# A change to a kernel

A Trainium2 kernel in raw Bass. Each change is traced through the code before it is run; then its result is given, and at the end why.

## The inputs

From the reference program:

~~~python
kernel_name = 'mk_perceiver_d4_seqx_r8_4cad73'
~~~

The reference program's inputs, by name, type and shape:

~~~text
x: float32 [4, 128, 128]
ctx_1024: float32 [4, 2048, 128]
mask_SxS2_bk1: bool [128, 2048]
L0_xattn_Wq: float32 [128, 128]
L0_xattn_bq: float32 [128]
L0_xattn_Wk: float32 [128, 128]
L0_xattn_bk: float32 [128]
L0_xattn_Wv: float32 [128, 128]
L0_xattn_bv: float32 [128]
L0_xattn_Wo: float32 [128, 128]
L0_xattn_bo: float32 [128]
L0_attn_ln_g: float32 [128]
L0_attn_ln_b: float32 [128]
L0_attn_w1_w: float32 [128, 128]
L0_attn_w1_b: float32 [128]
L0_attn_v1_w: float32 [128, 128]
L0_attn_v1_b: float32 [128]
L0_attn_w2_w: float32 [128, 128]
L0_attn_w2_b: float32 [128]
L0_attn_conv_w: float32 [128, 1, 3]
L0_attn_A_log: float32 [128, 16]
L0_attn_D_skip: float32 [128]
L0_attn_W_dt: float32 [128, 128]
L0_attn_b_dt: float32 [128]
L0_attn_W_B: float32 [128, 16]
L0_attn_W_C: float32 [128, 16]
L0_ffn_Wg: float32 [128, 8]
L0_ffn_W1: float32 [8, 128, 512]
L0_ffn_b1: float32 [8, 512]
L0_ffn_W2: float32 [8, 512, 128]
L0_ffn_b2: float32 [8, 128]
L1_xattn_Wq: float32 [128, 128]
L1_xattn_Wk: float32 [128, 128]
L1_xattn_Wv: float32 [128, 128]
L1_xattn_wq_h: float32 [128, 8]
L1_xattn_bq_h: float32 [8]
L1_xattn_wk_h: float32 [128, 8]
L1_xattn_bk_h: float32 [8]
L1_xattn_wv_h: float32 [128, 8]
L1_xattn_bv_h: float32 [8]
L1_xattn_Wo: float32 [128, 128]
L1_attn_Wqkv: float32 [128, 384]
L1_attn_bqkv: float32 [384]
L1_attn_Wproj: float32 [128, 128]
L1_attn_bproj: float32 [128]
L1_ffn_W_base: float32 [128, 128]
L1_ffn_b_base: float32 [128]
L1_ffn_W_enc: float32 [8, 128, 32]
L1_ffn_b_enc: float32 [8, 32]
L1_ffn_W_dec: float32 [8, 32, 128]
L1_ffn_b_dec: float32 [8, 128]
L1_ffn_W_down: float32 [8, 128, 64]
L1_ffn_b_down: float32 [8, 64]
L1_ffn_W_up: float32 [8, 64, 128]
L1_ffn_b_up: float32 [8, 128]
L1_ffn_connected_idx: int32 [8]
L2_xattn_Wq: float32 [128, 128]
L2_xattn_bq: float32 [128]
L2_xattn_Wk: float32 [128, 128]
L2_xattn_bk: float32 [128]
L2_xattn_Wv: float32 [128, 128]
L2_xattn_bv: float32 [128]
L2_attn_W_in: float32 [128, 128]
L2_attn_b_in: float32 [128]
L2_attn_B_mat: float32 [128, 16]
L2_attn_C_mat: float32 [16, 128]
L2_attn_W_B: float32 [128, 128]
L2_attn_b_B: float32 [128]
L2_attn_W_D: float32 [128, 128]
L2_attn_b_D: float32 [128]
L2_attn_W_out: float32 [128, 128]
L2_attn_b_out: float32 [128]
L2_attn_W_ig: float32 [128, 16]
L2_attn_b_ig: float32 [16]
L2_attn_W_fg: float32 [128, 16]
L2_attn_b_fg: float32 [16]
L2_attn_gamma: float32 [128]
L2_attn_beta: float32 [128]
L2_ffn_gate_w: float32 [16, 128]
L2_ffn_w1: float32 [16, 128, 512]
L2_ffn_w2: float32 [16, 512, 128]
L3_xattn_g_norm: float32 [128]
L3_xattn_null_kv: float32 [2, 64]
L3_xattn_Wq: float32 [128, 1024]
L3_xattn_Wkv: float32 [128, 2048]
L3_xattn_q_scale: float32 [64]
L3_xattn_k_scale: float32 [64]
L3_xattn_Wout: float32 [1024, 128]
L3_xattn_g_out: float32 [128]
L3_attn_Wq: float32 [128, 128]
L3_attn_Wk: float32 [128, 128]
L3_attn_Wv: float32 [128, 128]
L3_attn_Wfc: float32 [128, 128]
L3_attn_bfc: float32 [128]
L3_attn_gamma: float32 [128]
L3_attn_beta: float32 [128]
L3_ffn_input_ids: int32 [2, 64]
L3_ffn_gate_w: float32 [16, 128]
L3_ffn_gate_b: float32 [16]
L3_ffn_w13: float32 [16, 128, 128]
L3_ffn_w2: float32 [16, 128, 64]
L3_ffn_w13_s: float32 [128, 128]
L3_ffn_w2_s: float32 [128, 64]
~~~

## The kernel

This version passes the check below. Parts that the changes do not touch are left out, as marked.

~~~python
from contextlib import ExitStack
import concourse.bass as bass
import concourse.mybir as mybir
import numpy as np
F32 = mybir.dt.float32
I32 = mybir.dt.int32
U8 = mybir.dt.uint8
ALU = mybir.AluOpType
ACT = mybir.ActivationFunctionType
AX = mybir.AxisListType
P = 128
B = 4
T = B * P
S = 2048
NK = B * S
H = 16
HD = P // H
DH = 64
# ... lines 19 to 29 left out
    def sends(self, signal):
        self.made[signal] = self.made.get(signal, 0) + 1
        return 1
    def sent(self, signal):
        return self.made[signal]
    def due(self, signal, n=1, lag=0):
        self.seen[signal] = self.seen.get(signal, 0) + n
        value = self.seen[signal] - lag
        if isinstance(value, int) and value <= 0:
            return None
        return value * 16 if signal.startswith("dma_") else value
# ... lines 41 to 60 left out
def build(nc, d, cols, rows):
    with ExitStack() as ctx:
# ... lines 63 to 65 left out
        def sem(name):
            if name not in made:
                made[name] = ctx.enter_context(nc.semaphore(name))
            return made[name]
# ... lines 70 to 90 left out
        WK = sb("WK", [P, H * DH])
# ... lines 92 to 96 left out
        PSUM = ctx.enter_context(nc.psum_tensor("PSUM", [P, 8, 512], F32))
        WC = CK[:, :, :].rearrange("p a b -> p (a b)")[:, 0:n_c]
        SPENT = WB[:, cols["l0a_w1"][1]:cols["l2f_WgT"][1]]
        SPARE = CK[:, :, :].rearrange("p a b -> p (a b)")[:, n_c:]
        def w(name, rows_=P):
            part, at, n = cols[name]
            return {"a": WA, "b": WB, "c": WC}[part][0:rows_, at:at + n]
# ... lines 104 to 106 left out
        def bank(k, rows_=P):
            return PSUM[0:rows_, k, :]
# ... lines 109 to 116 left out
        PE = Engine(nc.tensor)
        AC = Engine(nc.scalar)
        DV = Engine(nc.vector)
        PO = Engine(nc.gpsimd)
        mm, tp = nc.tensor.matmul, nc.tensor.transpose
        act, ve = nc.scalar.activation, nc.vector
# ... lines 123 to 181 left out
        SHALF = SM[:, 112:128].rearrange("p (b j) -> p b j", b=B)
        BUP = SM[:, 136:140]
        OHT = SM[:, 512:1024]
        def PICKT_(b):
            return OHT[0:NA, b * P:(b + 1) * P]
        XP, XB, BX, IG, FG, HR, YT, YV = (ARENA[:, k * 512:(k + 1) * 512] for k in range(8))
        QSC = ARENA[:, 0:4096].rearrange("p (c n) -> p c n", c=8)
        KG = ARENA[:, 4096:12288].rearrange("p (g c n) -> p g c n", g=2, c=8)
        PR = ARENA[:, 12288:16384].rearrange("p (k n) -> p k n", k=2)
        VT = ARENA[:, 16384:18432].rearrange("p (k n) -> p k n", k=2)
        QN = ARENA[:, 12288:16384].rearrange("p (b n) -> p b n", b=B)
        Q2 = ARENA[:, 16384:18432].rearrange("p (k n) -> p k n", k=2)
        LS = (SPARE[:, 0:2048], SPARE[:, 2048:4096])
        L9INV, OT8 = W8[:, 0:1024], W8[:, 1024:2048]
        PN = SPENT[:, 0:2048]
        KEEP_T = [KEYS[:, 0, :], KEYS[:, 1, :], W8[:, 512:1024], W8[:, 1024:1536]]
        KSQ = [W8[:, 1536:2048], HT[:, :], QT[:, :], OT[:, :], HN[:, :, :].rearrange("p b f -> p (b f)"),
               ACC[:, :, :].rearrange("p b f -> p (b f)")]
        NRM = TMP
        SCR, NKH, QSS = (SPENT[:, k:k + 64] for k in (4096, 4160, 4224))
        NSS, TOP, LOW, SHIFT, SCRC, NKC = (SPENT[:, k:k + 1] for k in range(4416, 4422))
        OAT = ACC
        GROUPS = NK // 512
        TILES = NK // P
        N8, SLOTS = 16, 16 * CAPACITY
        HALF = SLOTS // 2
        PAIRS8 = N8 // 2
        PW = 2 * FC * CAPACITY
        E8 = [ARENA[:, 14336 + e * NW:14336 + (e + 1) * NW] if e < 4 else
              ARENA[:, 4096 + (e - 4) * NW:4096 + (e - 3) * NW] if e < 14 else
              W8[:, (e - 14) * NW:(e - 13) * NW] for e in range(N8)]
        PLACED = SPARE[:, 0:B * SLOTS]
        PLACED_T = ARENA[0:CAPACITY, 0:4 * T].rearrange("p (k n) -> p k n", k=4)
        HID8 = SPARE[:, 2560:2560 + PAIRS8 * PW]
        XD = ARENA[:, 2048:2048 + SLOTS]
        OS = ARENA[0:CAPACITY, 2688:2688 + 4 * P].rearrange("p (k n) -> p k n", k=2)
        KT3 = KS[:, 0:512]
        V3 = ARENA[:, 0:512].rearrange("p (b f) -> p b f", b=B)
        HP = ARENA[:, 0:1024].rearrange("p (k n) -> p k n", k=2)
        TG = ARENA[:, 1024:2048].rearrange("p (k n) -> p k n", k=2)
        PAIRS = 9
        E11 = ARENA[:, 2048:2048 + PAIRS * 3 * P].rearrange("p (k n) -> p k n", k=PAIRS)
        PICK2 = ARENA[0:16, 2048 + PAIRS * 3 * P:2048 + PAIRS * 3 * P + 16 * DH]
        def key_plan(n0):
            plan, n, added = [], n0, n0 // 4
            for g in range(16):
                first, second = (3, 2) if g < 8 else (2, 2) if g < 14 else (0, 0)
                halves = list(range(added, n // 4))
                halves = halves[:2 - added % 2]
                turns = [h // 2 for h in (plan[-1][2] if plan else []) if h % 2]
                plan.append((list(range(n, n + first)), list(range(n + first, n + first + second)), halves, turns))
                added, n = added + len(halves), n + first + second
            assert added == n // 4 and not plan[-1][2]
            return plan
        work_v, work_o = {}, {}
        turns = [0]
        def turn_of(table, at):
            table[at] = turns[0] % 2
            turns[0] += 1
        OUT_AT = 7
        turn_of(work_v, 0)
        turn_of(work_v, 1)
        for t in range(TILES):
            if t > OUT_AT and t % KEY_TILES == OUT_AT:
                turn_of(work_o, t // KEY_TILES - 1)
# ... lines 247 to 253 stand in the diff
            def load(dst, src, signal):
                sync.dma_start(dst, src).then_inc(sem(signal), 16)
            load(X[:, :, :], d["x"], "dma_x")
            load(WA[:, :], d["wa"], "dma_wa")
            for c in range(B):
                load(CT[:, c * S:(c + 1) * S], d["ctxT"][:, c * S:(c + 1) * S], "dma_ctx%d" % c)
            load(WK[:, :], d["wk"], "dma_wk")
            nc.sync.wait_ge(sem("dma_ctx3"), SP.due("dma_ctx3"))
            load(ROWS[:, :], d["rows"].broadcast_to([P, d["rows"].shape[1]]), "dma_rows")
            load(WB[:, :], d["wb"], "dma_wb")
            load(MASK8[:, :], d["mask"], "dma_mask")
            load(IDX[:, :], d["idx"].broadcast_to([P, 8]), "dma_idx")
            load(CK[:, :, :].rearrange("p a b -> p (a b)"), d["l0f_experts"], "dma_experts")
            def keep_keys(n0):
                for n in range(n0, n0 + 64):
                    nc.sync.wait_ge(sem("keys_kept"), n + 1)
                    sync.dma_start(d["keys"][n // 8, :, (n % 8) * 512:(n % 8 + 1) * 512], KEEP_T[n % 4])\
                        .then_inc(sem("dma_keys%d" % (n % 4)), 16)
            keep_keys(0)
            nc.sync.wait_ge(sem("x_ready"), SP.due("x_ready", n=3))
            load(CK[:, :, :], d["ctxk"], "dma_ck")
            keep_keys(64)
            nc.sync.wait_ge(sem("x_ready"), SP.due("x_ready", n=2))
            load(W8[:, :], d["l2f_experts"][:, 14 * NW:16 * NW], "dma_moe8_early")
            load(ARENA[:, 14336:14336 + 4 * NW], d["l2f_experts"][:, 0:4 * NW], "dma_moe8_early")
            nc.sync.wait_ge(sem("x_ready"), SP.due("x_ready", n=2))
            load(ARENA[:, 4096:4096 + 4 * NW], d["l2f_experts"][:, 4 * NW:8 * NW], "dma_moe8")
            load(ARENA[:, 4096 + 4 * NW:4096 + 10 * NW], d["l2f_experts"][:, 8 * NW:14 * NW], "dma_moe8_late")
            load(WC, d["wc"], "dma_wc")
            nc.sync.wait_ge(sem("x_ready"), SP.due("x_ready", n=2))
            for k in range(4):
                nc.sync.wait_ge(sem("dma_keys%d" % k), 16 * 32)
            for g in range(GROUPS):
                if g >= 2:
                    nc.sync.wait_ge(sem("l3x_scores"), 8 * (g - 1))
                sync.dma_start(KG[:, g % 2, :, :].rearrange("p c n -> p (c n)"), d["keys"][g]).then_inc(sem("dma_keys_back%d" % (g % 2)), 16)
            nc.sync.wait_ge(sem("x_ready"), SP.due("x_ready"))
            load(ARENA[:, 2048:2048 + d["l3f_experts"].shape[1]], d["l3f_experts"], "dma_experts")
            sync.wait_ge(sem("x_ready"), 12)
            sync.dma_start(d["out"], X[:, :, :]).then_inc(sem("out_written"), 16)
            sync.wait_ge(sem("out_written"), 16)
        @block.gpsimd
        def _(gpsimd):
            def norm_pool():
                nc.gpsimd.wait_ge(sem("variance"), PO.due("variance"))
                nc.gpsimd.tensor_tensor(RSTD[:, :], VE[:, :], MHALF[:, :], ALU.pow).then_inc(sem("rstd"), PO.sends("rstd"))
            nc.gpsimd.memset(MHALF[:, :], -0.5).then_inc(sem("halves"), PO.sends("halves"))
            nc.gpsimd.wait_ge(sem("halves"), 1)
            norm_pool()
            def key_squares(n0):
                for n in range(n0, n0 + 64):
                    nc.gpsimd.wait_ge(sem("keys_kept"), n + 1)
                    if n >= 6:
                        nc.gpsimd.wait_ge(sem("key_squares_added"), (n - 6) // 4 + 1)
                    nc.gpsimd.tensor_tensor(KSQ[n % 6], KEEP_T[n % 4], KEEP_T[n % 4], ALU.mult)\
                        .then_inc(sem("key_squares"), PO.sends("key_squares"))
            key_squares(0)
            nc.gpsimd.wait_ge(sem("x_ready"), PO.due("x_ready"))
            nc.gpsimd.memset(CB[:, :, 0:P + 2:P + 1], 0.0).then_inc(sem("l0a_pads"), PO.sends("l0a_pads"))
            norm_pool()
            norm_pool()
            for half in range(2):
                nc.gpsimd.wait_ge(sem("l0a_decay"), PO.due("l0a_decay"))
                cut = DA.rearrange("p (n t) -> p n t", t=P)[:, :, 0:1]
                nc.gpsimd.memset(cut, 0.0).then_inc(sem("l0a_decay_cut"), PO.sends("l0a_decay_cut"))
# ... lines 319 to 331 left out
            for t in range(TILES - 1):
# ... lines 333 to 336 left out
                nc.gpsimd.tensor_tensor(LS[b % 2], LS[b % 2], PR[:, t % 2, :], ALU.add)\
# ... lines 338 to 344 left out
        def _(scalar):
# ... lines 346 to 426 left out
            for half in range(2):
                if half:
                    nc.scalar.wait_ge(sem("l0a_scan"), AC.due("l0a_scan"))
                for n in range(8):
                    last = act(DA[:, n * 512:(n + 1) * 512], DT, ACT.Exp, scale=ANEG[:, half * 8 + n:half * 8 + n + 1])
# ... lines 432 to 536 left out
            def probs(t, half):
                nc.scalar.wait_ge(sem("l3x_scores_taken"), AC.due("l3x_scores_taken", n=2))
                p = PR[:, t % 2, half * 1024:(half + 1) * 1024]
# ... lines 540 to 549 left out
            for t in range(TILES):
                if t and t % KEY_TILES == 0:
                    nc.scalar.wait_ge(sem("l3x_values"), t)
                    nc.scalar.wait_ge(sem("l3x_out_kept"), t // KEY_TILES - 1)
                    act(OT8, PSUM[:, 6:8, :].rearrange("p c n -> p (c n)"), ACT.Copy).then_inc(sem("l3x_o_kept"), AC.sends("l3x_o_kept"))
                if t + 1 < TILES:
# ... lines 556 to 558 left out
                if t and t % KEY_TILES == 0:
                    nc.scalar.wait_ge(sem("l3x_l"), t // KEY_TILES)
                    act(L9INV, PSUM[:, 0:2, :].rearrange("p c n -> p (c n)"), ACT.Copy).then_inc(sem("l3x_l_kept"), AC.sends("l3x_l_kept"))
            nc.scalar.wait_ge(sem("l3x_values"), TILES)
            nc.scalar.wait_ge(sem("l3x_out_kept"), B - 1)
            act(OT8, PSUM[:, 6:8, :].rearrange("p c n -> p (c n)"), ACT.Copy).then_inc(sem("l3x_o_kept"), AC.sends("l3x_o_kept"))
# ... lines 565 to 588 left out
        def _(vector):
# ... lines 590 to 592 left out
                last.then_inc(sem("dve_step"), DV.sends("dve_step"))
                nc.vector.wait_ge(sem("dve_step"), DV.sent("dve_step"))
                for b in range(B):
                    last = ve.bn_aggr(MV[:, b, :], ST[:, b, :])
                last.then_inc(sem("dve_step"), DV.sends("dve_step"))
                nc.vector.wait_ge(sem("dve_step"), DV.sent("dve_step"))
# ... lines 599 to 609 left out
                last.then_inc(sem("dve_step"), DV.sends("dve_step"))
                nc.vector.wait_ge(sem("dve_step"), DV.sent("dve_step"))
                for b in range(B):
                    last = ve.bn_aggr(MV[:, b, :], ST[:, b, :])
                last.then_inc(sem("dve_step"), DV.sends("dve_step"))
                nc.vector.wait_ge(sem("dve_step"), DV.sent("dve_step"))
                ve.tensor_scalar(VE[:, :], MV[:, :, 1], EPS, None, ALU.add).then_inc(sem("variance"), DV.sends("variance"))
                nc.vector.wait_ge(sem("rstd"), DV.due("rstd"))
                ve.tensor_copy(RFIRST[:, :], RSTD[:, :]).then_inc(sem("dve_step"), DV.sends("dve_step"))
                nc.vector.wait_ge(sem("dve_step"), DV.sent("dve_step"))
                ve.tensor_tensor(VE[:, :], MV[:, :, 1], RFIRST[:, :], ALU.mult).then_inc(sem("dve_step"), DV.sends("dve_step"))
                nc.vector.wait_ge(sem("dve_step"), DV.sent("dve_step"))
                ve.tensor_tensor(VE[:, :], VE[:, :], RFIRST[:, :], ALU.mult).then_inc(sem("dve_step"), DV.sends("dve_step"))
                nc.vector.wait_ge(sem("dve_step"), DV.sent("dve_step"))
                ve.tensor_scalar(VE[:, :], VE[:, :], EPS, None, ALU.add).then_inc(sem("variance"), DV.sends("variance"))
                nc.vector.wait_ge(sem("rstd"), DV.due("rstd"))
                ve.tensor_tensor(RFIRST[:, :], RFIRST[:, :], RSTD[:, :], ALU.mult).then_inc(sem("dve_step"), DV.sends("dve_step"))
                nc.vector.wait_ge(sem("dve_step"), DV.sent("dve_step"))
# ... lines 628 to 633 left out
                ve.tensor_tensor(X[:, :, :], X[:, :, :], over(bias_row, B), ALU.add).then_inc(sem("dve_step"), DV.sends("dve_step"))
                nc.vector.wait_ge(sem("dve_step"), DV.sent("dve_step"))
# ... lines 636 to 639 left out
            def core_dve(groups, causal=None):
# ... lines 641 to 650 left out
                        ve.tensor_tensor(sx, s, over(causal, 4), ALU.add).then_inc(sem("dve_step"), DV.sends("dve_step"))
                        nc.vector.wait_ge(sem("dve_step"), DV.sent("dve_step"))
                        ve.tensor_reduce(MX[:, g % 2, :], sx, AX.X, ALU.max).then_inc(sem("dve_step"), DV.sends("dve_step"))
                        nc.vector.wait_ge(sem("dve_step"), DV.sent("dve_step"))
# ... lines 655 to 657 left out
                        ve.tensor_reduce(MX[:, g % 2, :], s, AX.X, ALU.max).then_inc(sem("dve_step"), DV.sends("dve_step"))
                        nc.vector.wait_ge(sem("dve_step"), DV.sent("dve_step"))
# ... lines 660 to 672 left out
                ve.reciprocal(L_INV[:, 0:4 * groups], L_SUM[:, 0:4 * groups]).then_inc(sem("dve_step"), DV.sends("dve_step"))
                nc.vector.wait_ge(sem("dve_step"), DV.sent("dve_step"))
# ... lines 675 to 704 left out
                .then_inc(sem("dve_step"), DV.sends("dve_step"))
            nc.vector.wait_ge(sem("dve_step"), DV.sent("dve_step"))
            ve.scalar_tensor_tensor(out=conv, in0=CB[:, :, 1:P + 1], scalar=w("l0a_conv")[:, 1:2], in1=conv,
                                    op0=ALU.mult, op1=ALU.add).then_inc(sem("dve_step"), DV.sends("dve_step"))
            nc.vector.wait_ge(sem("dve_step"), DV.sent("dve_step"))
# ... lines 710 to 720 left out
                .then_inc(sem("dve_step"), DV.sends("dve_step"))
            nc.vector.wait_ge(sem("dve_step"), DV.sent("dve_step"))
# ... lines 723 to 726 left out
                .then_inc(sem("dve_step"), DV.sends("dve_step"))
            nc.vector.wait_ge(sem("dve_step"), DV.sent("dve_step"))
# ... lines 729 to 735 left out
            ve.tensor_tensor(DTU, DT, U, ALU.mult).then_inc(sem("dve_step"), DV.sends("dve_step"))
            nc.vector.wait_ge(sem("dve_step"), DV.sent("dve_step"))
            for half in range(2):
                for n in range(8):
                    nc.vector.wait_ge(sem("l0a_bc"), DV.due("l0a_bc"))
                    if half:
                        nc.vector.wait_ge(sem("l0a_added"), DV.due("l0a_added"))
                    ve.tensor_tensor(DBU[:, n * 512:(n + 1) * 512], bank(SPREAD_BANKS[(n + half * 16) % 6]), DTU, ALU.mult)\
# ... lines 744 to 748 left out
                for n in range(8):
                    nc.vector.wait_ge(sem("l0a_bc"), DV.due("l0a_bc"))
                    ve.tensor_tensor(DBU[:, n * 512:(n + 1) * 512], HS[:, n * 512:(n + 1) * 512],
                                     bank(SPREAD_BANKS[(n + 8 + half * 16) % 6]), ALU.mult)\
# ... lines 753 to 755 left out
                .then_inc(sem("dve_step"), DV.sends("dve_step"))
            nc.vector.wait_ge(sem("dve_step"), DV.sent("dve_step"))
# ... lines 758 to 763 left out
            ve.tensor_copy(LG[:, 0:32], PSUM[:, 5, 0:32]).then_inc(sem("dve_step"), DV.sends("dve_step"))
            nc.vector.wait_ge(sem("dve_step"), DV.sent("dve_step"))
# ... lines 766 to 769 left out
            last.then_inc(sem("dve_step"), DV.sends("dve_step"))
            nc.vector.wait_ge(sem("dve_step"), DV.sent("dve_step"))
# ... lines 772 to 775 left out
                .then_inc(sem("dve_step"), DV.sends("dve_step"))
            nc.vector.wait_ge(sem("dve_step"), DV.sent("dve_step"))
            nc.vector.wait_ge(sem("gate_exp"), DV.due("gate_exp"))
            ve.tensor_tensor(gx, gx, lg, ALU.mult).then_inc(sem("dve_step"), DV.sends("dve_step"))
            nc.vector.wait_ge(sem("dve_step"), DV.sent("dve_step"))
            ve.tensor_reduce(GS, gx, AX.X, ALU.add).then_inc(sem("dve_step"), DV.sends("dve_step"))
            nc.vector.wait_ge(sem("dve_step"), DV.sent("dve_step"))
            ve.reciprocal(GS, GS).then_inc(sem("dve_step"), DV.sends("dve_step"))
            nc.vector.wait_ge(sem("dve_step"), DV.sent("dve_step"))
# ... lines 785 to 787 left out
            ve.memset(EACC[:, :, :], 0.0).then_inc(sem("dve_step"), DV.sends("dve_step"))
            nc.vector.wait_ge(sem("dve_step"), DV.sent("dve_step"))
# ... lines 790 to 792 left out
                    ve.tensor_tensor(X[:, :, :], X[:, :, :], bank4(7), ALU.add).then_inc(sem("dve_step"), DV.sends("dve_step"))
                    nc.vector.wait_ge(sem("dve_step"), DV.sent("dve_step"))
# ... lines 795 to 804 left out
            ve.tensor_copy(NEG, MASK8[:, :]).then_inc(sem("dve_step"), DV.sends("dve_step"))
            nc.vector.wait_ge(sem("dve_step"), DV.sent("dve_step"))
            ve.tensor_scalar(KEEP, NEG, -1.0, 1.0, ALU.mult, ALU.add).then_inc(sem("dve_step"), DV.sends("dve_step"))
            nc.vector.wait_ge(sem("dve_step"), DV.sent("dve_step"))
            ve.tensor_scalar(NEG, NEG, MASKED, None, ALU.mult).then_inc(sem("dve_step"), DV.sends("dve_step"))
# ... lines 810 to 829 left out
            ve.reciprocal(LINV, LSUM).then_inc(sem("dve_step"), DV.sends("dve_step"))
# ... lines 831 to 933 left out
            ve.reciprocal(LINV, LSUM).then_inc(sem("dve_step"), DV.sends("dve_step"))
# ... lines 935 to 972 left out
            def block9_scales_dve():
# ... lines 974 to 993 left out
                nc.vector.wait_ge(sem("dve_step"), DV.sent("dve_step"))
                ve.tensor_reduce(NSS, NKH, AX.X, ALU.add).then_inc(sem("dve_step"), DV.sends("dve_step"))
                nc.vector.wait_ge(sem("dve_step"), DV.sent("dve_step"))
                ve.tensor_scalar(NSS, NSS, 1e-24, None, ALU.max).then_inc(sem("l3x_null_square"), DV.sends("l3x_null_square"))
                nc.vector.wait_ge(sem("l3x_null_square"), DV.sent("l3x_null_square"))
                nc.vector.wait_ge(sem("key_norms"), DV.due("key_norms"))
                ve.reciprocal(RK[:, :, :], RK[:, :, :]).then_inc(sem("dve_step"), DV.sends("dve_step"))
                nc.vector.wait_ge(sem("dve_step"), DV.sent("dve_step"))
                nc.vector.wait_ge(sem("l3x_null_rnorm"), DV.due("l3x_null_rnorm"))
                ve.tensor_scalar(NKC, w("l3x_nkc"), NSS, None, ALU.mult).then_inc(sem("dve_step"), DV.sends("dve_step"))
                nc.vector.wait_ge(sem("dve_step"), DV.sent("dve_step"))
                ve.tensor_copy(NKH[:, 0:32], NKC.broadcast_to([P, 32])).then_inc(sem("l3x_null_key"), DV.sends("l3x_null_key"))
                nc.vector.wait_ge(sem("l3x_null_key"), DV.sent("l3x_null_key"))
            norm_dve(X)
            nc.vector.wait_ge(sem("logits"), DV.due("logits"))
            lp = PSUM[:, 5, 0:B * 16].rearrange("p (b e) -> p b e", b=B)
            lg = LG.rearrange("p (b e) -> p b e", b=B)
            gx = GX.rearrange("p (b e) -> p b e", b=B)
            ve.tensor_reduce(GS, lp, AX.X, ALU.max).then_inc(sem("dve_step"), DV.sends("dve_step"))
            nc.vector.wait_ge(sem("dve_step"), DV.sent("dve_step"))
            ve.tensor_tensor(lg, lp, each(GS, 16), ALU.is_equal).then_inc(sem("l2f_onehot"), DV.sends("l2f_onehot"))
            nc.vector.wait_ge(sem("l2f_onehot"), DV.sent("l2f_onehot"))
            ve.tensor_tensor(gx, lp, each(GS, 16), ALU.subtract).then_inc(sem("gate_shifted"), DV.sends("gate_shifted"))
            nc.vector.wait_ge(sem("gate_shifted"), DV.sent("gate_shifted"))
            nc.vector.wait_ge(sem("l2f_places"), DV.due("l2f_places"))
            ve.tensor_tensor(GATE, PSUM[:, 6, 0:B * 16], LG, ALU.mult).then_inc(sem("dve_step"), DV.sends("dve_step"))
            nc.vector.wait_ge(sem("dve_step"), DV.sent("dve_step"))
            slots = row("iota")[:, 1:CAPACITY + 1]
            ve.tensor_tensor(PLACED.rearrange("p (a c) -> p a c", c=CAPACITY), each(GATE, CAPACITY),
                             over(slots, B * 16), ALU.is_equal)\
                .then_inc(sem("l2f_onehot"), DV.sends("l2f_onehot"))
            nc.vector.wait_ge(sem("l2f_onehot"), DV.sent("l2f_onehot"))
            nc.vector.wait_ge(sem("gate_exp"), DV.due("gate_exp"))
            ve.tensor_reduce(GS, gx, AX.X, ALU.add).then_inc(sem("dve_step"), DV.sends("dve_step"))
            nc.vector.wait_ge(sem("dve_step"), DV.sent("dve_step"))
            ve.reciprocal(GS, GS).then_inc(sem("dve_step"), DV.sends("dve_step"))
            nc.vector.wait_ge(sem("dve_step"), DV.sent("dve_step"))
            block9_scales_dve()
            nc.vector.wait_ge(sem("l2f_part_kept"), DV.due("l2f_part_kept", n=2))
            for g in range(PAIRS8):
                due = DV.due("l2f_combined", lag=2)
                if due is not None:
                    nc.vector.wait_ge(sem("l2f_combined"), due)
                for i in range(2):
                    nc.vector.wait_ge(sem("l2f_turned"), DV.due("l2f_turned"))
                    ve.tensor_copy(PLACED_T[:, 2 * (g % 2) + i, :], bank(1 + i, CAPACITY))\
                        .then_inc(sem("l2f_turned_kept"), DV.sends("l2f_turned_kept"))
            nc.vector.wait_ge(sem("l2f_combined"), DV.due("l2f_combined", n=0))
            for b in range(B):
                last = ve.scalar_tensor_tensor(out=X[:, b, :], in0=PSUM[:, 7, b * P:(b + 1) * P], scalar=GS[:, b:b + 1],
                                               in1=X[:, b, :], op0=ALU.mult, op1=ALU.add)
            last.then_inc(sem("x_ready"), DV.sends("x_ready"))
            nc.vector.wait_ge(sem("x_ready"), DV.sent("x_ready"))
            norm_twice_dve()
            q4 = QN.rearrange("p b (h e) -> p b h e", h=H)
            for b in range(B):
                nc.vector.wait_ge(sem("l3x_squares"), DV.due("l3x_squares"))
                ve.tensor_reduce(QSS[:, b * H:(b + 1) * H], Q2[:, b % 2, :].rearrange("p (h e) -> p h e", h=H),
                                 AX.X, ALU.add)\
                    .then_inc(sem("l3x_squares_summed"), DV.sends("l3x_squares_summed"))
            nc.vector.wait_ge(sem("l3x_squares_summed"), DV.sent("l3x_squares_summed"))
            ve.tensor_scalar(QSS, QSS, 1e-24, None, ALU.max).then_inc(sem("l3x_squares_ready"), DV.sends("l3x_squares_ready"))
            nc.vector.wait_ge(sem("l3x_squares_ready"), DV.sent("l3x_squares_ready"))
            nc.vector.wait_ge(sem("l3x_norms"), DV.due("l3x_norms"))
            ve.reciprocal(QSS, QSS).then_inc(sem("dve_step"), DV.sends("dve_step"))
            nc.vector.wait_ge(sem("dve_step"), DV.sent("dve_step"))
# ... lines 1060 to 1066 stand in the diff
                    nc.vector.wait_ge(sem("l3x_scores"), 2 * t + q // 2 + 1)
                if q == 0:
                    if t >= 2:
                        nc.vector.wait_ge(sem("l3x_values"), t - 1)
                        nc.vector.wait_ge(sem("l3x_summed"), t - 1)
                r, i = q // 2, q % 2
                rk = RK[:, t // 4, :].rearrange("p (t j x) -> p t j x", t=4, j=4)[:, t % 4, :, 2 * r + i]
                ve.tensor_tensor(PR[:, k, q * 512:(q + 1) * 512].rearrange("p (j n) -> p j n", j=4),
                                 PSUM[:, 2 + q, :].rearrange("p (j n) -> p j n", j=4), each(rk, P), ALU.mult)\
                    .then_inc(sem("l3x_scores_taken"), DV.sends("l3x_scores_taken"))
            def value_rows(t):
                nc.vector.wait_ge(sem("l3x_value_rows"), 2 * t + 1)
                if t >= 2:
                    nc.vector.wait_ge(sem("l3x_values"), t - 1)
                ve.tensor_copy(VT[:, t % 2, 0:512], bank(work_v[2 * t]))\
                    .then_inc(sem("l3x_first_values_kept"), DV.sends("l3x_first_values_kept"))
            def begin_sums(b):
                if b >= 2:
                    nc.vector.wait_ge(sem("l3x_l"), b - 1)
                ve.tensor_scalar(LS[b % 2], PN, w("l3x_first")[:, b:b + 1], None, ALU.mult)\
                    .then_inc(sem("l3x_l_begun"), DV.sends("l3x_l_begun"))
            def invert_sums(b, k):
                if k == 0:
                    nc.vector.wait_ge(sem("l3x_l_kept"), b + 1)
                ve.reciprocal(L9INV[:, k * 256:(k + 1) * 256], L9INV[:, k * 256:(k + 1) * 256])\
                    .then_inc(sem("dve_step"), DV.sends("dve_step"))
            def scale_out(b):
                nc.vector.wait_ge(sem("dve_step"), DV.sent("dve_step"))
                nc.vector.wait_ge(sem("l3x_o_kept"), b + 1)
# ... lines 1096 to 1107 stand in the diff
                ve.tensor_copy(OAT[:, b, :], PSUM[:, work_o[b], 0:P]).then_inc(sem("l3x_out_kept"), DV.sends("l3x_out_kept"))
            value_rows(0)
            nc.vector.wait_ge(sem("l3x_null"), DV.due("l3x_null"))
            begin_sums(0)
            for q in range(4):
                scale(0, q)
            for t in range(TILES):
                more = t + 1 < TILES
                begins = more and (t + 1) % KEY_TILES == 0
                b, k = t // KEY_TILES - 1, t % KEY_TILES
                if more:
                    scale(t + 1, 0)
                    scale(t + 1, 1)
                if t > OUT_AT and t % KEY_TILES == OUT_AT:
                    finish_out(t // KEY_TILES - 1)
                if more:
                    value_rows(t + 1)
                    scale(t + 1, 2)
                    scale(t + 1, 3)
                if begins:
                    begin_sums((t + 1) // KEY_TILES)
                if b >= 0 and 1 <= k <= 4:
                    invert_sums(b, k - 1)
                if b >= 0 and k == 5:
                    scale_out(b)
            finish_last()
            finish_out(B - 1)
            nc.vector.wait_ge(sem("l3x_out_kept"), DV.sent("l3x_out_kept"))
            norm_dve(OAT, turned=False)
            ve.tensor_tensor(ACC[:, :, :], HN[:, :, :], over(row("l3x_go"), B), ALU.mult)\
                .then_inc(sem("dve_step"), DV.sends("dve_step"))
            nc.vector.wait_ge(sem("dve_step"), DV.sent("dve_step"))
            ve.tensor_tensor(X[:, :, :], X[:, :, :], ACC[:, :, :], ALU.add).then_inc(sem("x_ready"), DV.sends("x_ready"))
            nc.vector.wait_ge(sem("x_ready"), DV.sent("x_ready"))
            norm_dve(X)
            lift_dve(row("l3a_bfc"))
            nc.vector.wait_ge(sem("v_rows"), DV.due("v_rows"))
            ve.tensor_copy(V3, bank4(7)).then_inc(sem("v_kept"), DV.sends("v_kept"))
            nc.vector.wait_ge(sem("v_kept"), DV.sent("v_kept"))
            core_dve(1, w("causal"))
            nc.vector.wait_ge(sem("values_summed"), DV.due("values_summed"))
            ve.tensor_tensor(ACC[:, :, :], bank4(6), each(L_INV[:, 0:B], P), ALU.mult)\
                .then_inc(sem("dve_step"), DV.sends("dve_step"))
            nc.vector.wait_ge(sem("dve_step"), DV.sent("dve_step"))
            ve.tensor_tensor(ACC[:, :, :], ACC[:, :, :], V3, ALU.add).then_inc(sem("dve_step"), DV.sends("dve_step"))
            nc.vector.wait_ge(sem("dve_step"), DV.sent("dve_step"))
            norm_dve(ACC)
            tail_dve()
            norm_dve(X)
            nc.vector.wait_ge(sem("l3f_scores"), DV.due("l3f_scores"))
            lg = LG.rearrange("p (b e) -> p b e", b=B)
            gx = GX.rearrange("p (b e) -> p b e", b=B)
            ve.tensor_scalar(LG, LG, 0.5, 0.5, ALU.mult, ALU.add).then_inc(sem("dve_step"), DV.sends("dve_step"))
            nc.vector.wait_ge(sem("dve_step"), DV.sent("dve_step"))
            ve.tensor_tensor(gx, lg, over(row("l3f_gb"), B), ALU.add).then_inc(sem("dve_step"), DV.sends("dve_step"))
            nc.vector.wait_ge(sem("dve_step"), DV.sent("dve_step"))
            for b in range(B):
                last = ve.max(M8[:, b, :], gx[:, b, :])
            last.then_inc(sem("dve_step"), DV.sends("dve_step"))
            nc.vector.wait_ge(sem("dve_step"), DV.sent("dve_step"))
            ve.tensor_tensor(gx, gx, M8[:, :, 3:4].broadcast_to([P, B, 16]), ALU.is_ge)\
                .then_inc(sem("dve_step"), DV.sends("dve_step"))
            nc.vector.wait_ge(sem("dve_step"), DV.sent("dve_step"))
            ve.tensor_tensor(lg, lg, gx, ALU.mult).then_inc(sem("dve_step"), DV.sends("dve_step"))
            nc.vector.wait_ge(sem("dve_step"), DV.sent("dve_step"))
            ve.tensor_reduce(GS, lg, AX.X, ALU.add).then_inc(sem("dve_step"), DV.sends("dve_step"))
            nc.vector.wait_ge(sem("dve_step"), DV.sent("dve_step"))
            ve.reciprocal(GS, GS).then_inc(sem("dve_step"), DV.sends("dve_step"))
# ... lines 1176 to 1206 left out
        def _(tensor):
# ... lines 1208 to 1222 left out
            def add_squares(halves):
                for h in halves:
# ... lines 1225 to 1227 left out
                    for j in range(4):
                        last = mm(PSUM[32 * j:32 * j + 32, 0, :], w("l3x_pick")[:, 32 * (h % 2):32 * (h % 2) + 32],
                                  KSQ[(4 * h + j) % 6], start=h % 2 == 0, stop=h % 2 == 1, skip_group_check=True)
# ... lines 1231 to 1346 left out
            def add_state(half, n):
                nc.tensor.wait_ge(sem("l0a_bc_taken"), 16 * half + 8 + n + 1)
                mm(bank(1), ident, DBU[:, n * 512:(n + 1) * 512], start=half == 0 and n == 0,
                    stop=half == 1 and n == 7, skip_group_check=True)\
                    .then_inc(sem("l0a_added"), PE.sends("l0a_added"))
            for half in range(2):
                for k in range(22 * half, 16 * half + 14):
                    spread(k)
                for n in range(8):
                    add_state(half, n)
                    if 16 * half + 14 + n < 32:
                        spread(16 * half + 14 + n)
# ... lines 1359 to 1419 left out
            def pieces_pe(part):
                for j in range(H):
                    at = part * P + j * HD
# ... lines 1423 to 1474 left out
            mm(PSUM[:, 5, 0:32], w("ones"), SM[:, 0:32], start=True, stop=True).then_inc(sem("l1f_loss"), PE.sends("l1f_loss"))
            nc.tensor.wait_ge(sem("l1f_losses"), PE.due("l1f_losses"))
            for b in range(B):
                sl = slice(b * P, (b + 1) * P)
# ... lines 1479 to 1506 left out
            for b in range(B):
                sl = slice(b * P, (b + 1) * P)
# ... lines 1509 to 1515 left out
            for b in range(B):
                for c in range(b + 1):
                    last = mm(PSUM[:, 6, b * 16:(b + 1) * 16], w("upto") if c == b else w("ones"),
# ... lines 1519 to 1528 left out
                if due is not None:
                    nc.tensor.wait_ge(sem("hidden_kept"), due)
                for i in range(2):
                    e = 2 * g + i
                    for c in range(FC):
                        at = (i * FC + c) * CAPACITY
                        last = mm(PSUM[:, 3 + g % 2, at:at + CAPACITY], E8[e][:, c * P:(c + 1) * P],
                                  XD[:, e * CAPACITY:(e + 1) * CAPACITY], start=True, stop=True)
                last.then_inc(sem("hidden"), PE.sends("hidden"))
            def turn_placed(g):
                if g:
                    nc.tensor.wait_ge(sem("l2f_turned_kept"), 2 * g)
                for i in range(2):
                    for b in range(B):
                        at = b * SLOTS + (2 * g + i) * CAPACITY
                        last = tp(PSUM[0:CAPACITY, 1 + i, b * P:(b + 1) * P], PLACED[:, at:at + CAPACITY], ident)
                    last.then_inc(sem("l2f_turned"), PE.sends("l2f_turned"))
            def second(g):
                nc.tensor.wait_ge(sem("hidden_kept"), N2 * FC + g + 1)
                for i in range(2):
                    for c in range(FC):
                        h = g * PW + (i * FC + c) * CAPACITY
                        last = mm(PSUM[0:CAPACITY, 5 + g % 2, i * P:(i + 1) * P], HID8[:, h:h + CAPACITY],
                                  E8[2 * g + i][:, FF + c * P:FF + (c + 1) * P], start=c == 0, stop=c == FC - 1)
                last.then_inc(sem("l2f_part"), PE.sends("l2f_part"))
            def combine(g):
                nc.tensor.wait_ge(sem("l2f_turned_kept"), 2 * g + 2)
                nc.tensor.wait_ge(sem("l2f_part_kept"), 2 + g + 1)
                for i in range(2):
                    for b in range(B):
                        last = mm(PSUM[:, 7, b * P:(b + 1) * P], PLACED_T[:, 2 * (g % 2) + i, b * P:(b + 1) * P],
                                  OS[:, g % 2, i * P:(i + 1) * P], start=g == 0 and i == 0 and b == 0,
                                  stop=g == PAIRS8 - 1 and i == 1, skip_group_check=True)
                last.then_inc(sem("l2f_combined"), PE.sends("l2f_combined"))
            nc.tensor.wait_ge(sem("dma_moe8_early"), PE.due("dma_moe8_early", n=2))
            nc.tensor.wait_ge(sem("l2f_part_kept"), PE.due("l2f_part_kept"))
            first(0)
            nc.tensor.wait_ge(sem("l2f_part_kept"), PE.due("l2f_part_kept"))
            first(1)
            for g in range(PAIRS8):
                turn_placed(g)
                if g == 0:
                    nc.tensor.wait_ge(sem("dma_moe8"), PE.due("dma_moe8"))
                if g == 2:
                    nc.tensor.wait_ge(sem("dma_moe8_late"), PE.due("dma_moe8_late"))
                second(g)
                if g + 2 < PAIRS8:
                    first(g + 2)
                if g:
                    combine(g - 1)
            combine(PAIRS8 - 1)
            freed = [None, None]
            def take(k):
                if freed[k] is not None:
                    nc.tensor.wait_ge(sem(freed[k][0]), freed[k][1])
            def value_rows(t, half):
                k = work_v[2 * t + half]
                take(k)
                mm(bank(k), CT[:, t * P:(t + 1) * P], w("l3x_Wv")[:, half * 512:(half + 1) * 512], start=True, stop=True)\
                    .then_inc(sem("l3x_value_rows"), PE.sends("l3x_value_rows"))
                freed[k] = (("l3x_first_values_kept", "l3x_last_values_kept")[half], t + 1)
            nc.tensor.wait_ge(sem("dma_wc"), PE.due("dma_wc"))
            turn_pe()
            nc.tensor.wait_ge(sem("turned_kept"), PE.due("turned_kept"))
            for b in range(B):
                for c in range(2):
# ... lines 1595 to 1601 stand in the diff
            freed[0] = freed[1] = ("l3x_q_scaled", 1)
            value_rows(0, 0)
            value_rows(0, 1)
            nc.tensor.wait_ge(sem("l3x_q_scaled"), B)
            nc.tensor.wait_ge(sem("l3x_null_key"), PE.due("l3x_null_key"))
            for b in range(B):
                for q in range(4):
                    r = DH * (q % 2)
                    c0 = 4 * (q // 2)
                    last = mm(PSUM[32 * b:32 * b + 32, 2 + q, :], NKH[r:r + DH, 0:32], QSC[r:r + DH, c0:c0 + 4, b * P:(b + 1) * P],
                              start=True, stop=True)
            last.then_inc(sem("l3x_null_scores"), PE.sends("l3x_null_scores"))
            nc.tensor.wait_ge(sem("l3x_null"), PE.due("l3x_null"))
            def scores(t):
                b, g = t // KEY_TILES, t // 4
                if t % 4 == 0:
                    nc.tensor.wait_ge(sem("dma_keys_back%d" % (g % 2)), 16 * (g // 2 + 1))
                for half in range(2):
                    if t:
                        nc.tensor.wait_ge(sem("l3x_scores_taken"), 4 * (t - 1) + 2 * half + 2)
                    for j in range(4):
                        c = 4 * half + j
                        for i in range(2):
                            last = mm(PSUM[:, 2 + 2 * half + i, j * P:(j + 1) * P],
                                      KG[DH * i:DH * (i + 1), g % 2, c, (t % 4) * P:(t % 4 + 1) * P],
                                      QSC[DH * i:DH * (i + 1), c, b * P:(b + 1) * P], start=True, stop=True)
                    last.then_inc(sem("l3x_scores"), PE.sends("l3x_scores"))
            def null_values(b):
                if b:
                    nc.tensor.wait_ge(sem("l3x_o_kept"), b)
                for q in range(4):
                    i = q % 2
                    mm(PSUM[DH * i:DH * (i + 1), 6 + q // 2, :], w("l3x_nvr")[32 * b:32 * b + 1, :],
                       PN[32 * b:32 * b + 1, q * 512:(q + 1) * 512], start=True, stop=False, skip_group_check=True)
            def values(t):
                nc.tensor.wait_ge(sem("l3x_probs"), 2 * t + 2)
                nc.tensor.wait_ge(sem("l3x_first_values_kept"), t + 1)
                nc.tensor.wait_ge(sem("l3x_last_values_kept"), t + 1)
                for c in range(8):
                    for i in range(2):
                        at = ((c // 4) * 2 + i) * 512 + (c % 4) * P
                        last = mm(PSUM[DH * i:DH * (i + 1), 6 + c // 4, (c % 4) * P:(c % 4 + 1) * P],
                                  VT[:, t % 2, (2 * c + i) * DH:(2 * c + i + 1) * DH], PR[:, t % 2, at:at + P],
                                  start=False, stop=t % KEY_TILES == KEY_TILES - 1, skip_group_check=True)
                last.then_inc(sem("l3x_values"), PE.sends("l3x_values"))
            def finish_sums(b):
                end = b == B - 1
                nc.tensor.wait_ge(sem("l3x_summed"), KEY_TILES * (b + 1) - end)
                take(0)
# ... lines 1651 to 1676 stand in the diff
            scores(0)
            for t in range(TILES):
                more = t + 1 < TILES
                if more:
                    scores(t + 1)
                if t > OUT_AT and t % KEY_TILES == OUT_AT:
                    finish_out(t // KEY_TILES - 1)
                if more:
                    value_rows(t + 1, 0)
                    value_rows(t + 1, 1)
                if t and t % KEY_TILES == 0:
                    finish_sums(t // KEY_TILES - 1)
                if t % KEY_TILES == 0:
# ... lines 1690 to 1695 stand in the diff
            mm(bank(5), w("l3a_Wq"), HT[:, :], start=True, stop=True).then_inc(sem("l3a_qk"), PE.sends("l3a_qk"))
            mm(bank(6), w("l3a_Wk"), HT[:, :], start=True, stop=True).then_inc(sem("l3a_qk"), PE.sends("l3a_qk"))
            for b in range(B):
                last = mm(PSUM[:, 7, b * P:(b + 1) * P], hT(b), w("l3a_Wv"), start=True, stop=True)
            last.then_inc(sem("v_rows"), PE.sends("v_rows"))
            nc.tensor.wait_ge(sem("l3a_qk_kept"), PE.due("l3a_qk_kept", n=2))
            nc.tensor.wait_ge(sem("v_kept"), PE.due("v_kept"))
            core_pe(1, lambda g, j: QT[:, j * P:(j + 1) * P], lambda g, j: KT3[:, j * P:(j + 1) * P],
                    lambda g, j: V3[:, j, :], lambda g, j: PSUM[:, 6, j * P:(j + 1) * P])
            turn_pe()
            nc.tensor.wait_ge(sem("turned_kept"), PE.due("turned_kept"))
            tail_pe(w("l3a_Wfc"))
            turn_pe()
            nc.tensor.wait_ge(sem("turned_kept"), PE.due("turned_kept"))
            logits_pe(w("l3f_WgT"), 16)
            nc.tensor.wait_ge(sem("dma_experts"), PE.due("dma_experts"))
            def up(p):
                k = p % 2
                due = PE.due("l3f_h", lag=2)
                if due is not None:
                    nc.tensor.wait_ge(sem("l3f_h"), due)
                for c in range(2):
                    last = mm(bank(1 + 2 * k + c), E11[:, p, c * P:(c + 1) * P], HT[:, :], start=True, stop=True)
                last.then_inc(sem("l3f_up"), PE.sends("l3f_up"))
            def gate(p):
                if p < PAIRS - 1:
                    mm(bank(5 + p % 2), PICK2[:, p * P:(p + 1) * P], GT[0:16, :], start=True, stop=True)\
                        .then_inc(sem("l3f_gate"), PE.sends("l3f_gate"))
            def down(p):
                nc.tensor.wait_ge(sem("l3f_h"), p + 1)
                rows_ = P if p < PAIRS - 1 else DH
                for b in range(B):
                    last = mm(PSUM[:, 7, b * P:(b + 1) * P], HP[0:rows_, p % 2, b * P:(b + 1) * P],
                              E11[0:rows_, p, 2 * P:3 * P], start=p == 0 and b == 0, stop=p == PAIRS - 1, skip_group_check=True)
                last.then_inc(sem("l3f_down"), PE.sends("l3f_down"))
            up(0)
            up(1)
            nc.tensor.wait_ge(sem("gates_ready"), PE.due("gates_ready"))
            for b in range(B):
                last = tp(PSUM[0:16, 6, b * P:(b + 1) * P], GATE[:, b * 16:(b + 1) * 16], ident)
            last.then_inc(sem("gates_turned"), PE.sends("gates_turned"))
            nc.tensor.wait_ge(sem("gates_kept"), PE.due("gates_kept"))
            gate(0)
            gate(1)
            for p in range(PAIRS):
                down(p)
                if p + 2 < PAIRS:
                    up(p + 2)
                    gate(p + 2)
def pack(parts):
    where, out, at = {}, [], 0
    for name, a in parts:
        full = np.zeros((P, a.shape[1]), a.dtype)
        full[:a.shape[0]] = a
        where[name] = (at, a.shape[1])
        out.append(full)
        at += a.shape[1]
    return where, np.concatenate(out, axis=1)
def lay_out(i):
    c = lambda v: np.ascontiguousarray(v)
    col = lambda v: v.reshape(-1, 1)
    eye = np.eye(P, dtype=np.float32)
    k = np.arange(P)
    a = [("ident", eye), ("ones", np.ones((P, P), np.float32)),
         ("headmask", (k[:, None] // HD == np.arange(H)[None]).astype(np.float32)),
         ("l0x_WqT", i["L0_xattn_Wq"].T), ("l0x_WkT", i["L0_xattn_Wk"].T), ("l0x_WvT", i["L0_xattn_Wv"].T),
# ... lines 1762 to 1765 left out
    b = [("causal", np.where(k[:, None] >= k[None], 0.0, FAR).astype(np.float32)),
# ... lines 1767 to 1797 left out
         ("l3x_pick", np.stack([(k[:, None] // DH + 2 * r == np.arange(32)[None]) for r in range(2)], 1).reshape(P, 64).astype(np.float32)),
# ... lines 1799 to 1801 left out
    cc = [("l3x_Wq", i["L3_xattn_Wq"]),
          ("l3x_Wv", wkv[:, H * DH:]),
# ... lines 1804 to 1812 left out
    for part, parts in (("a", a), ("b", b), ("c", cc)):
        where, arrays["w" + part] = pack(parts)
        cols.update({n: (part, *v) for n, v in where.items()})
# ... lines 1816 to 1821 left out
    arrays["wk"] = c(wkv[:, :H * DH])
# ... lines 1823 to 1835 left out
    for p in range(9):
        for q in range(2):
# ... lines 1838 to 1840 left out
            pairs[p, :, q * DH:(q + 1) * DH] = w13e[:DH].T
            pairs[p, :, P + q * DH:P + (q + 1) * DH] = w13e[DH:].T
            pairs[p, q * DH:(q + 1) * DH, 2 * P:] = w2e.T
    pick = np.repeat(np.eye(P, 16, dtype=np.float32), DH, axis=1)
# ... lines 1845 to 1858 left out
~~~

## The check

Each version is built for the chip and then run in the instruction-level simulator with its race detector on. The run must end, and the outputs must be finite and agree with the reference within bounds. A version can fail by a data race, a semaphore race, a deadlock, NaN or inf, wrong values, a read of memory that it has not written, or a refusal by the build. The simulator fills memory that was never written with NaN and refuses most reads of bytes that still belong to an earlier tile.

## Change 1, to the kernel above

~~~diff
--- before.py
+++ after.py
@@ -247,7 +247,7 @@
             if t + 1 < TILES:
                 turn_of(work_v, 2 * t + 2)
                 turn_of(work_v, 2 * t + 3)
-        work_o[B - 1] = 2
+        work_o[B - 1] = 0
         block = ctx.enter_context(nc.Block())
         @block.sync
         def _(sync):
@@ -1060,7 +1060,7 @@
             for b in range(B):
                 q = PSUM[:, 2 * b:2 * b + 2, :].rearrange("p c (h e) -> p (c h) e", e=DH)
                 ve.tensor_tensor(q4[:, b, :, :], q, each(QSS[:, b * H:(b + 1) * H], DH), ALU.mult)\
-                    .then_inc(sem("l3x_q_rows"), DV.sends("l3x_q_rows"))
+                    .then_inc(sem("l3x_inverted"), DV.sends("l3x_inverted"))
             def scale(t, q):
                 k = t % 2
                 if q % 2 == 0:
@@ -1096,12 +1096,14 @@
                 ve.tensor_tensor(OT8, OT8, L9INV, ALU.mult).then_inc(sem("l3x_o_ready"), DV.sends("l3x_o_ready"))
             def finish_last():
                 nc.vector.wait_ge(sem("l3x_l"), B)
+                for k in range(2):
+                    half = slice(k * 256, (k + 1) * 256)
+                    ve.reciprocal(L9INV[:, half], PSUM[:, 0, half]).then_inc(sem("l3x_inverted"), DV.sends("l3x_inverted"))
                 nc.vector.wait_ge(sem("l3x_o_kept"), B)
                 for k in range(2):
-                    half = slice(k * 512, (k + 1) * 512)
-                    ve.reciprocal(L9INV[:, half], bank(k)).then_inc(sem("dve_step"), DV.sends("dve_step"))
-                    nc.vector.wait_ge(sem("dve_step"), DV.sent("dve_step"))
-                    ve.tensor_tensor(OT8[:, half], OT8[:, half], L9INV[:, half], ALU.mult)\
+                    nc.vector.wait_ge(sem("l3x_l"), B + k + 1)
+                    part = OT8.rearrange("p (c n) -> p c n", c=2)[:, :, k * 256:(k + 1) * 256]
+                    ve.tensor_tensor(part, part, PSUM[:, 4 - 2 * k:6 - 2 * k, 0:256], ALU.mult)\
                         .then_inc(sem("l3x_o_ready"), DV.sends("l3x_o_ready"))
             def finish_out(b):
                 nc.vector.wait_ge(sem("l3x_out"), b + 1)
@@ -1595,7 +1597,7 @@
                     last = mm(bank(2 * b + c), hT(b), w("l3x_Wq")[:, c * 512:(c + 1) * 512], start=True, stop=True)
                 last.then_inc(sem("l3x_q"), PE.sends("l3x_q"))
             for b in range(B):
-                nc.tensor.wait_ge(sem("l3x_q_rows"), PE.due("l3x_q_rows"))
+                nc.tensor.wait_ge(sem("l3x_inverted"), PE.due("l3x_inverted"))
                 for c in range(8):
                     last = tp(PSUM[:, 2 * b + c // 4, (c % 4) * P:(c % 4 + 1) * P], QN[:, b, c * P:(c + 1) * P], ident)
                 last.then_inc(sem("l3x_q_turned"), PE.sends("l3x_q_turned"))
@@ -1651,26 +1653,40 @@
                 take(1)
                 for q in range(4):
                     i = q % 2
-                    last = mm(PSUM[DH * i:DH * (i + 1), q // 2, :], w("ones")[:, 0:DH], LS[b % 2][:, q * 512:(q + 1) * 512],
-                              start=True, stop=not end, skip_group_check=True)
+                    if end:
+                        mm(PSUM[32 * q:32 * q + 32, 0, :], w("ones")[:, 0:32], LS[b % 2][:, q * 512:(q + 1) * 512],
+                           start=True, stop=False, skip_group_check=True)
+                    else:
+                        last = mm(PSUM[DH * i:DH * (i + 1), q // 2, :], w("ones")[:, 0:DH], LS[b % 2][:, q * 512:(q + 1) * 512],
+                                  start=True, stop=True, skip_group_check=True)
                 if end:
                     for q in range(4):
-                        i = q % 2
-                        last = mm(PSUM[DH * i:DH * (i + 1), q // 2, :], w("ones")[:, 0:DH],
+                        last = mm(PSUM[32 * q:32 * q + 32, 0, :], w("ones")[:, 0:32],
                                   PR[:, (TILES - 1) % 2, q * 512:(q + 1) * 512], start=False, stop=True, skip_group_check=True)
                 last.then_inc(sem("l3x_l"), PE.sends("l3x_l"))
                 freed[0] = freed[1] = ("l3x_l_kept", b + 1)
+            def spread_last():
+                for k in range(2):
+                    nc.tensor.wait_ge(sem("l3x_inverted"), B + k + 1)
+                    if k == 0:
+                        nc.tensor.wait_ge(sem("l3x_scores_taken"), 4 * TILES)
+                    for q in range(4):
+                        i = q % 2
+                        last = mm(PSUM[DH * i:DH * (i + 1), 4 - 2 * k + q // 2, 0:256], w("ones")[32 * q:32 * q + 1, 0:DH],
+                                  L9INV[32 * q:32 * q + 1, k * 256:(k + 1) * 256], start=True, stop=True, skip_group_check=True)
+                    last.then_inc(sem("l3x_l"), PE.sends("l3x_l"))
             def finish_out(b):
                 k = work_o[b]
                 if b < B - 1:
                     take(k)
                 else:
                     nc.tensor.wait_ge(sem("l3x_scores_taken"), 4 * TILES)
-                for c in range(8):
-                    if c % 4 == 0:
-                        nc.tensor.wait_ge(sem("l3x_o_ready"), b + 1 + (b == B - 1 and c == 4))
+                for n in range(8):
+                    c = (0, 1, 4, 5, 2, 3, 6, 7)[n] if b == B - 1 else n
+                    if n % 4 == 0:
+                        nc.tensor.wait_ge(sem("l3x_o_ready"), b + 1 + (b == B - 1 and n == 4))
                     last = mm(PSUM[:, k, 0:P], OT8[:, c * P:(c + 1) * P], w("l3x_Wout")[:, c * P:(c + 1) * P],
-                              start=c == 0, stop=c == 7)
+                              start=n == 0, stop=n == 7)
                 last.then_inc(sem("l3x_out"), PE.sends("l3x_out"))
                 if b < B - 1:
                     freed[k] = ("l3x_out_kept", b + 1)
@@ -1690,6 +1706,7 @@
                     null_values(t // KEY_TILES)
                 values(t)
             finish_sums(B - 1)
+            spread_last()
             finish_out(B - 1)
             turn_pe()
             nc.tensor.wait_ge(sem("turned_kept"), PE.due("turned_kept"))
~~~

### Trace

1. The diff, in order.
- `work_o[B - 1]` goes from 2 to 0, so the last output projection uses PSUM bank 0.
- The q-scaling increment `l3x_q_rows` becomes `l3x_inverted` on the Vector engine, and the matching TensorE wait is renamed.
- `finish_last` puts two reciprocals from bank 0 into L9INV[:, 0:512], then two multiplies of OT8 by banks 4:6 and 2:4.
- `finish_sums` at the end uses 32-row outputs in bank 0 only.
- The new `spread_last` writes banks 4, 5, then 2, 3, and signals `l3x_l`.
- `finish_out` reorders c for b = 3, and `spread_last()` is called before it.

2. Do the counts on `l3x_inverted` mix? The Vector engine sends 4 in the q loop, and the TensorE `due` calls wait for 1, 2, 3, 4. `finish_last` sends 5 and 6, and `spread_last` waits for `B + k + 1` = 5 and 6. All increments come from the Vector engine in program order. The two reciprocals start only after `l3x_l` reaches 4, long after TensorE passed its waits for 1 to 4. No printed line outside the diff names `l3x_q_rows`; lines left out cannot be checked. The counts agree.

3. `l3x_l` next. `finish_sums` runs for b = 0..3 and gives 1..4; `spread_last` gives 5 and 6. Waits: `begin_sums` needs 1 and 2; the ScalarE wait `t // KEY_TILES` needs at most 3 (t = 48); `finish_last` needs 4, then `B + k + 1` = 5 and 6. TensorE is the only sender, so no other increment can meet them.

4. Could the tail lock up? TensorE: `finish_sums(3)` waits `l3x_summed` 16*4 - 1 = 63, matching the Pool loop over `TILES - 1`, then `take(0)` and `take(1)`, and sends l3x_l = 4. Vector: waits 4, issues both reciprocals (5, 6), and waits `l3x_o_kept` 4. ScalarE sends that after `l3x_values` 64 and `l3x_out_kept` 3, both earlier on TensorE and in the Vector loop at t = 55. TensorE meanwhile needs inverted 5, `l3x_scores_taken` 256 (4 per tile for 64 tiles, all sent before `finish_last`), and 6. Nothing in the second TensorE step waits on a multiply. `l3x_o_ready` is 3 after `scale_out` for b = 0..2, then 4 and 5; `finish_out(3)` waits `b + 1` = 4 and then 5. No cycle appears.

5. The new sums. For q = 0..3, the output is PSUM[32q:32q+32, 0, :] with lhsT `w("ones")[:, 0:32]`, K = 128, N = 512: one bank. Does a later `start=True` wipe an earlier q's bits? The Trainium skill's PSUM page states that `first_mm` clears the bank only in the 32-partition quadrants written; each q has its own quadrant. The second pass with `start=False` adds PR of tile 63, slot 1. `values(63)` waited `l3x_probs` 128 just before, so that PR is ready. Rows 32q..32q+31 all hold the sum for q, and all 128 partitions of bank 0 are written, so the full-height reciprocal meets no unwritten row.

6. Is L9INV free when the reciprocals write it, now ahead of the `l3x_o_kept` wait? Earlier accesses: the ScalarE copy for b = 2, which `invert_sums(2, 0)` waited for as `l3x_l_kept` 3; and the `scale_out(2)` read at t = 53, whose `l3x_o_ready` 3 TensorE waited for in `finish_out(2)` at t = 55, before it sent l3x_l 4. The write is therefore ordered by semaphores, not only by queue position.

7. `spread_last` operands. For q, lhsT is ones[32q:32q+1, 0:64] and rhs is L9INV[32q:32q+1, 256k:256k+256], same start partition, K = 1, output [64, 256] at partitions 64*(q%2). `null_values(3)` already runs this form with row 96 and output start 0 or 64. Rows 0, 32, 64, 96 hold the inverses written under L9INV by the reciprocals, covered by inverted 5 and 6.

8. Row tiles: within one k, q = 0 (row tile 0, partitions 0..63) and q = 1 (row tile 32, partitions 64..127) write bank 4 back to back. Could that be a bank conflict? The skill's PSUM page quotes AWS that different row tiles must not access one bank together, while its measured collision is for one bank × quadrant. Here the quadrants are {0,1} against {2,3}, and the page reports different quadrants clean for two engines; it gives no measured row-tile pair on split quadrants. q = 0 and q = 2 share quadrants but use banks 4 and 5. A remaining doubt, with disjoint bytes in either case.

9. Banks 2..5 against readers. The last score readers are the `scale(63, q)` calls, covered by `l3x_scores_taken` 256, waited at k == 0 and so ahead of k = 1 too. While the Vector engine reads bank 0 (second reciprocal), TensorE writes 4 and 5; while it reads 4 and 5, TensorE writes 2 and 3. Each multiply waits for its own `l3x_l`, after the last matmul of that k.

10. Bank 0 reused as the output. `finish_out(3)` follows `spread_last`, which waited inverted 6: both reciprocals have finished reading. The `take(0)` in `finish_sums(3)` covered the earlier value rows. `finish_out` on the Vector side waits `l3x_out` 4 and reads `work_o[3]` = 0, columns 0:128. Later turns on TensorE wait on norms that follow `l3x_out_kept`.

11. Index match. OT8 block c sits at (c//4)*512 + (c%4)*128, with head 2c+i on partitions 64i. For k = 0, `part` is [128, 2, 256]: blocks 0, 1 and 4, 5. The factor PSUM[64i.., 4 + cc, 0:256] holds q = 2cc + i, columns 0:256, and the sums used at = ((c//4)*2 + i)*512 + (c%4)*128, the same q and column. For k = 1, banks 2:4 with columns 256:512: blocks 2, 3, 6, 7. The new order `(0, 1, 4, 5, 2, 3, 6, 7)` consumes exactly blocks 0, 1, 4, 5 after o_ready 4 and the rest after 5. `start` and `stop` follow n. Weights use the same c. Only one input of the multiply lies in PSUM, which the skill's PSUM page allows.

12. The removed `dve_step` waits ordered reciprocal to multiply on the Vector engine. The multiply no longer reads L9INV, and the OT8 halves are disjoint, with ScalarE's write covered by `l3x_o_kept` 4. Other `dve_step` counts come from `sent`, so they follow.

13. Weighing: counts, indices and reuse of banks all close. The riskiest new access is TensorE's reuse of bank 0 in `finish_out(3)`, closed by `nc.tensor.wait_ge(sem("l3x_inverted"), B + k + 1)` with k = 1. The row-tile pair in step 8 is the only open doubt. The forecast is a pass.

Verdict before the run: it passes the check (chance of passing: 86 in 100).

### Result

The version passed the check. It also gave the right result on a Trainium2 chip.

## Why change 1 passed

A near version failed with a data race:

~~~text
PsumBankConflict: PSUM bank conflict (core 0): PE WRITE(PSUM) and the earlier DVE READ(PSUM) both use PSUM bank 4, partitions 0-31, and nothing orders them: the earlier instruction is DVE instruction #908 and engine PE is only synchronized with DVE instructions through #907.
Prior Instruction I-4561 : DVE TensorTensor wait:S[l3x_l]>=5 out=[dt.float32@W8_set+1024:[[2048, 128], [512, 2], [1, 256]]] in=[dt.float32@W8_set+1024:[[2048, 128], [512, 2], [1, 256]], dt.float32@PSUM_set+2048:[[4096, 128], [512, 2], [1, 256]]] op=AluOpType.mult  update:S[l3x_o_ready]++1
[cut]
~~~

From that version to this one:

~~~diff
--- before.py
+++ after.py
@@ -248,5 +248,5 @@
                 turn_of(work_v, 2 * t + 2)
                 turn_of(work_v, 2 * t + 3)
-        work_o[B - 1] = 2
+        work_o[B - 1] = 0
         block = ctx.enter_context(nc.Block())
         @block.sync
@@ -1104,5 +1104,5 @@
                     nc.vector.wait_ge(sem("l3x_l"), B + k + 1)
                     part = OT8.rearrange("p (c n) -> p c n", c=2)[:, :, k * 256:(k + 1) * 256]
-                    ve.tensor_tensor(part, part, PSUM[:, 4:6, k * 256:(k + 1) * 256], ALU.mult)\
+                    ve.tensor_tensor(part, part, PSUM[:, 4 - 2 * k:6 - 2 * k, 0:256], ALU.mult)\
                         .then_inc(sem("l3x_o_ready"), DV.sends("l3x_o_ready"))
             def finish_out(b):
@@ -1673,5 +1673,5 @@
                     for q in range(4):
                         i = q % 2
-                        last = mm(PSUM[DH * i:DH * (i + 1), 4 + q // 2, k * 256:(k + 1) * 256], w("ones")[32 * q:32 * q + 1, 0:DH],
+                        last = mm(PSUM[DH * i:DH * (i + 1), 4 - 2 * k + q // 2, 0:256], w("ones")[32 * q:32 * q + 1, 0:DH],
                                   L9INV[32 * q:32 * q + 1, k * 256:(k + 1) * 256], start=True, stop=True, skip_group_check=True)
                     last.then_inc(sem("l3x_l"), PE.sends("l3x_l"))
~~~

The weak place is the overlap in `spread_last`. TensorE's second round starts on `l3x_inverted` 6, which the Vector engine sends from its second reciprocal, before either multiply. Nothing makes TensorE wait for the first multiply.

In the near version, that multiply read `PSUM[:, 4:6, k * 256:(k + 1) * 256]`. The message shows it as #908, waiting `l3x_l` >= 5, at PSUM offset 2048, which is bank 4, with two banks of 256 columns. PE was ordered only through #907, likely the second reciprocal. The PE write is cut from the message; likely it is a k = 1 matmul into `4 + q // 2`, columns 256:512. Its columns differ, but its bank and quadrant are the same.

Deciding rule: two engines need an order for the same bank and quadrant, disjoint columns included. The message and the Trainium skill's PSUM page agree.

Now `4 - 2 * k + q // 2` puts round 1 in banks 2 and 3, while the first multiply reads 4 and 5. `work_o[B - 1] = 0` belongs with it: `finish_out` starts after `l3x_o_ready` 4, when the second multiply may still read bank 2. Bank 0 is free by `l3x_inverted` 6. Leaving the output in bank 2 was not run.

The trace in hindsight. The forecast was right. Step 9 decided it: "while it reads 4 and 5, TensorE writes 2 and 3", with steps 3 and 4 giving the counts 4, 5, 6 and step 10 closing bank 0. Step 10's "Later turns on TensorE wait on norms" rests on the left-out body of `turn_pe`, and step 2 says that other uses of `l3x_q_rows` could not be checked. The check's pass closes both for the simulator. Step 8's doubt over two row tiles in bank 4 on different quadrants is not settled by the simulator; the chip run gave the right result, which shows no harm in that run, not a rule.

To carry over. When a change lets TensorE fill a second part of PSUM while the Vector engine may still read the first, check the bank and quadrant of each, not the columns. Then check that the next output's bank is one whose last reader TensorE has already waited for.
